# Two int8-activation, ternary-weight feed-forward layers with per-item adapters and depthwise convolution

A Trainium2 kernel in raw Bass, and a series of changes to it. Each change is traced through the code, then its result is given.

The kernel runs two layers over B items of 512 tokens, and a language id per item selects the adapter and normalisation weights, a second id per item the linear weights. Layer 0 works on pairs of 128-token tiles: `run` calls `slot` on each compute engine, and `in_slot` gives the pair for each pipeline stage, lagging by 0 to 3 slots, or one slot ahead for `coming`. SP issues the per-item loads and stores, PE does transposes and matmuls into PSUM, ACT rounds, evacuates and applies GELU and SiLU, DVE does statistics and scales, and Pool does rounding and small scale arithmetic. `seam` joins the layers and `slot2` runs layer 1, which reuses bytes of `xb` for `apad`, `y`, `ry` and part of `lowb`. Order between engines comes from explicit semaphores, whose wait targets mostly count pairs or items.

## The inputs

The reference program's inputs, by name, type and shape:

~~~text
x: float32 [8, 512, 256]
itok_B_0_8: int32 [8]
itok_B_0_7: int32 [8]
L0_cond_W1: float32 [10, 256, 64]
L0_cond_b1: float32 [10, 64]
L0_cond_W2: float32 [10, 64, 256]
L0_cond_b2: float32 [10, 256]
L0_cond_gamma: float32 [10, 256]
L0_cond_beta: float32 [10, 256]
L0_ffn_W1: float32 [1024, 256]
L0_ffn_b1: float32 [1024]
L0_ffn_W2: float32 [256, 1024]
L0_ffn_b2: float32 [256]
L1_cond_weight: float32 [8, 256, 256]
L1_cond_bias: float32 [8, 256]
L1_ffn_w1: float32 [1024, 256]
L1_ffn_conv_w: float32 [1024, 1, 3]
L1_ffn_conv_b: float32 [1024]
L1_ffn_w2: float32 [256, 1024]
~~~

## The kernel

This version passes the check below. Parts that the changes do not touch are left out, as marked.

~~~python
from contextlib import ExitStack
import numpy as np
import concourse.bass as bass
from concourse import mybir
ALU = mybir.AluOpType
ACT = mybir.ActivationFunctionType
AX_X = mybir.AxisListType.X
F32 = mybir.dt.float32
F16 = mybir.dt.float16
BF16 = mybir.dt.bfloat16
I32 = mybir.dt.int32
P = 128
OFFSET = 1536.0
ROUND = float(3 << 22) + 0x6600
QMAX = 127.0
QEPS = 1e-5
LN_EPS = 1e-5
def build_program(nc, t):
    B, S, D = t["x"].shape
    H = t["w1a"].shape[1]
    A = t["cw1"].shape[2]
    L = t["cw1"].shape[0]
    NS = t["cwl1"].shape[0]
    KD = D // P
    KH = H // P
    TB = S // P
    PAIRS = B * TB // 2
    NW = float(H * D)
    assert TB == 4 and KD == 2 and KH == 8 and S == 512 and A == 64 and B % 2 == 0
    with ExitStack() as ctx:
        def sb(name, shape, dt=F32):
            return ctx.enter_context(nc.sbuf_tensor(name, shape, dt))
        def sem(name):
            return ctx.enter_context(nc.semaphore(name))
        def sems(name, n):
            return [sem(f"{name}{k}") for k in range(n)]
        def wait(eng, s, n):
            if isinstance(n, int) and n <= 0:
                return
            eng.wait_ge(s, n)
        psum = ctx.enter_context(nc.psum_tensor("banks", [P, 8, 512], F32))
        def bank(k, n=1):
            return psum[:, k, :] if n == 1 else psum[:, k:k + n, :]
        def bank16(k, dt):
            return psum[:, k, :].bitcast(dt)
# ... lines 46 to 50 left out
        ids_sb = sb("ids_sb", [1, 2 * B], I32)
        raw_all = sb("raw_all", [P, 4, KD * H])
        raw = [raw_all[:, n, :] for n in range(4)]
        tern = [sb(f"tern{n}", [P, KD * H], BF16) for n in range(4)]
        wsum = sb("wsum", [P, 4])
        ws = sb("ws", [P, 4])
        thr = sb("thr", [P, 4])
        nthr = sb("nthr", [P, 4])
        iws = sb("iws", [P, 4])
        bias9b = sb("bias9b", [9, H], BF16)
        b1c = sb("b1c", [P, KH])
        b1rest = [sb(f"b1rest{k}", [P, KH]) for k in range(3)]
        b1parts = sb("b1parts", [P, 3, KH], BF16)
        b2f = sb("b2f", [P, D])
        taps = sb("taps", [P, KH, 3])
        convb = sb("convb", [P, KH])
        w_up0 = tern[0][:, :].rearrange("p (k h) -> p k h", k=KD)
        w_dn0 = tern[1][:, :].rearrange("p (k d) -> p k d", k=KH)
        w_up1 = tern[2][:, :].rearrange("p (k h) -> p k h", k=KD)
        w_dn1 = tern[3][:, :].rearrange("p (k d) -> p k d", k=KH)
        xtok = sb("xtok", [P, TB, D])
        xT = sb("xT", [P, KD, S])
        cw1 = sb("cw1_sb", [P, KD, A])
        cb1 = sb("cb1_sb", [A, 1])
        cw2 = sb("cw2_sb", [A + 1, D])
        gam = sb("gam", [P, D])
        bet = sb("bet", [P, D])
        hT = sb("hT", [A + 1, S])
        xx = sb("xx", [P, 2, D])
        stats = sb("stats", [P, 2, 6])
        mv = sb("mv", [P, 2, 2])
        vare = sb("vare", [P, 2])
        rstd = sb("rstd", [P, 2])
        zg = sb("zg", [P, 2, D])
        z = [sb(f"z{k}", [P, 2, D]) for k in range(2)]
        amz = sb("amz", [P, 2])
        sz = sb("sz", [P, 2])
        qsz = [sb(f"qsz{k}", [P, 2]) for k in range(2)]
        dqz = [sb(f"dqz{k}", [P, 2]) for k in range(2)]
        rz = sb("rz", [P, 2, D])
        qshi = sb("qshi", [P, 2], BF16)
        qsr1 = sb("qsr1", [P, 2])
        qsmid = sb("qsmid", [P, 2], BF16)
        qsr2 = sb("qsr2", [P, 2])
        qc = sb("qc", [P, 2, 3, 3], BF16)
        qT = [sb(f"qT{k}", [P, 2, KD, P], BF16) for k in range(2)]
        qcT = [sb(f"qcT{k}", [9, 2, P], BF16) for k in range(2)]
        g1 = [sb(f"g1_{k}", [P, H]) for k in range(2)]
        am1 = [sb(f"am1_{k}", [P, 1]) for k in range(2)]
        s1 = [sb(f"s1_{k}", [P, 1]) for k in range(2)]
        qs1 = [sb(f"qs1_{k}", [P, 1]) for k in range(2)]
        dq1 = [[sb(f"dq1_{r}_{k}", [P, 1]) for k in range(2)] for r in range(2)]
        r1 = [sb(f"r1_{k}", [P, H]) for k in range(2)]
        q1T = [sb(f"q1T{k}", [P, KH, P], BF16) for k in range(2)]
        xb = sb("xb", [P, PAIRS, 2, D])
        lowb = 2 * [r1[0][:, :].bitcast(BF16)] + [xb[:, 0:2, :, :].rearrange("p n a d -> p (n a d)").bitcast(BF16)]
# ... lines 107 to 109 left out
        BANK_W = [7, 1, 7, 1]
# ... lines 111 to 114 left out
        s_raw = sems("s_raw", 4)
        s_wsum = sem("s_wsum")
        s_wtot = sem("s_wtot")
        s_wsc = sem("s_wsc")
        s_low = sem("s_low")
        s_tern = sems("s_tern", 4)
        s_b1 = sem("s_b1")
        s_b1dram = sem("s_b1dram")
        s_b9 = sem("s_b9")
        s_ids = sem("s_ids")
        s_ldT = sem("s_ldT")
        s_ldx = sem("s_ldx")
        s_ldw2 = sem("s_ldw2")
        s_ldgb = sem("s_ldgb")
        s_hmm = sem("s_hmm")
        s_relu = sem("s_relu")
        s_admm = sem("s_admm")
        s_xx = sem("s_xx")
        s_stats = sem("s_stats")
# ... lines 134 to 138 left out
        s_amz = sem("s_amz")
        s_sz = sem("s_sz")
        s_qsz = sem("s_qsz")
        s_dqz = sem("s_dqz")
        s_rz = sem("s_rz")
# ... lines 144 to 160 left out
        scratch = nc.dram_tensor("x_after_layer0", (B, P, TB, D), F32, kind="Internal").ap()
        b1_scratch = nc.dram_tensor("b1_parts", (3, P, KH), BF16, kind="Internal").ap()
        xb_flat = xb[:, :, :, :].rearrange("p n a d -> p (n a d)")
        x2 = [sb(f"x2_{k}", [P, TB, D]) for k in range(2)]
        wl1 = [sb(f"wl1_{k}", [P, KD, D]) for k in range(2)]
        bl1 = [sb(f"bl1_{k}", [P, D]) for k in range(2)]
        x2T = sb("x2T", [P, TB, KD, P])
        SP2 = S + 2
        Y0 = KH * SP2
        y = xb_flat[:, Y0:Y0 + TB * D].rearrange("p (t d) -> p t d", t=TB)
        amy = sb("amy", [P, TB])
        sy = sb("sy", [P, TB])
        qsy = sb("qsy", [P, TB])
        dqy = sb("dqy", [P, TB])
        ry = xb_flat[:, Y0 + TB * D:Y0 + 2 * TB * D].rearrange("p (t d) -> p t d", t=TB)
        yT = [sb(f"yT{k}", [P, KD, S], BF16) for k in range(2)]
        dqb = [sb(f"dqb{k}", [P, S]) for k in range(2)]
        apad = xb_flat[:, 0:Y0].rearrange("p (f s) -> p f s", f=KH)
        low3 = xb_flat[:, Y0 + 2 * TB * D:Y0 + 3 * TB * D].bitcast(BF16)
        lowb = lowb + [low3]
        conv = [raw_all[:, 2 * k:2 * k + 2, :].rearrange("p a (f s) -> p (a f) s", s=S) for k in range(2)]
# ... lines 182 to 190 left out
        KT = KH // 2
# ... lines 192 to 199 left out
        p_amy = sem("p_amy")
        p_sy = sem("p_sy")
        p_qsy = sem("p_qsy")
        p_dqy = sem("p_dqy")
        p_ry = sems("p_ry", 2)
        p_yT = sem("p_yT")
# ... lines 206 to 226 left out
        def in_slot(i, sp, lag, n):
            k = sp - lag
            if isinstance(i, int) and not 0 <= 2 * i + k < n:
                return None
            return 2 * i + k, k % 2, i + (k - k % 2) // 2
        def item(ap, n):
            return ap[bass.ds(n, 1)].squeeze(0)
        def pair(n):
            return n, n % 2, n // 2
        def on(op, b, *k):
            if 0 <= b < B:
                op(b, *k)
        def run(slot, seam, slot2, eng, after=()):
            for k in range(6):
                slot(k // 2, k % 2)
                if k in after:
                    after[k]()
            with eng.Fori(3, B - 1) as i:
                slot(i, 0)
                slot(i, 1)
            slot(B - 1, 0)
            slot(B - 1, 1)
            seam()
            for s in range(1, B + 3):
                slot2(s)
        x_tiles = t["x"].rearrange("b (t p) d -> b p t d", p=P)
        xT_tiles = t["xT"].rearrange("(k p) (b s) -> b p k s", p=P, b=B)
        cw1_all = t["cw1"].rearrange("l (k p) a -> l p k a", p=P)
        out_tiles = t["out"].rearrange("b (t p) d -> b t p d", p=P)
        wl_all = t["cwl1"].rearrange("l (k p) o -> l p k o", p=P)
        block = ctx.enter_context(nc.Block())
        @block.sync
        def _(sp):
            sp.dma_start(ids_sb[:, 0:B], t["ids0"]).then_inc(s_ids, 16)
            sp.dma_start(ids_sb[:, B:2 * B], t["ids1"]).then_inc(s_ids, 16)
            sp.wait_ge(s_ids, 32)
            def language(b):
                return sp.value_load(ids_sb[0:1, bass.ds(b, 1)], min_val=0, max_val=L - 1)
            def load_adapter_in(b):
                wait(sp, s_hmm, b)
                wait(sp, s_relu, b)
                lang = language(b)
                sp.dma_start(xT[:, :, :], item(xT_tiles, b)).then_inc(s_ldT, 16)
                sp.dma_start(cw1[:, :, :], item(cw1_all, lang)).then_inc(s_ldT, 16)
                sp.dma_start(cb1[:, :], item(t["cb1"], lang)).then_inc(s_ldT, 16)
            def load_tokens(b, s):
                lang = language(b)
# ... lines 274 to 277 left out
                wait(sp, s_xb, s)
                sp.dma_start(xtok[:, :, :], item(x_tiles, b)).then_inc(s_ldx, 16)
                wait(sp, s_z, s)
                sp.dma_start(gam[:, :], t["gamma"][bass.ds(lang, 1), :].to_broadcast([P, D])).then_inc(s_ldgb, 16)
                sp.dma_start(bet[:, :], t["beta"][bass.ds(lang, 1), :].to_broadcast([P, D])).then_inc(s_ldgb, 16)
            def slot(i, sp_):
                if not isinstance(i, int) or 0 <= i < B - 1:
                    if sp_ == 0:
                        load_adapter_in(i + 1)
                    else:
                        load_tokens(i + 1, 2 * i + 2)
                if (c := in_slot(i, sp_, 3, PAIRS)):
                    n, par, h = c
                    sp.wait_ge(s_x1[1], n + 1)
                    sp.dma_start(item(scratch, h)[:, 2 * par:2 * par + 2, :], x1[par][:, :, :]) \
                        .then_inc(s_st1[par], 16)
# ... lines 294 to 312 left out
            def slot2(s):
                on(load2, s + 1)
                on(store2, s - 3)
                on(load_residual, s - 1)
            load_adapter_in(0)
            load_tokens(0, 0)
            sp.wait_ge(s_b1, 6)
            sp.dma_start(b1_scratch.rearrange("j p k -> p j k"), b1parts[:, :, :]).then_inc(s_b1dram, 16)
            sp.wait_ge(s_b1dram, 16)
            for i in range(3):
                sp.dma_start(bias9b[3 * i:3 * i + 3, :], b1_scratch.rearrange("j p k -> j (p k)")) \
                    .then_inc(s_b9, 16)
            slot(0, 0)
            slot(0, 1)
            slot(1, 0)
            slot(1, 1)
            with sp.Fori(2, B - 1) as i:
                slot(i, 0)
                slot(i, 1)
            slot(B - 1, 0)
            slot(B - 1, 1)
            load2(0)
            slot(B, 0)
            slot(B, 1)
            slot(B + 1, 0)
            for s in range(B + 3):
# ... lines 339 to 342 left out
        def _(act):
# ... lines 344 to 361 left out
            act.activation(idb[:, :], id32[:, :], ACT.Copy).then_inc(s_ident, 1)
            act.wait_ge(s_ldT, 48)
            load_weights(1)
            def slot(i, sp):
                a1, a2, b_, c_ = (in_slot(i, sp, lag, PAIRS) for lag in range(4))
                def round_z():
                    n, par, h = a2
                    act.wait_ge(s_qsz, n + 1)
                    wait(act, s_zT, n)
                    for k in range(2):
                        ins = act.activation(rz[:, k, :], z[par][:, k, :], ACT.Copy, scale=qsz[par][:, k:k + 1],
                                             bias=ROUND)
                    ins.then_inc(s_rz, 1)
                def untranspose_z():
                    n, par, h = a2
                    act.wait_ge(s_zT, n + 1)
                    wait(act, s_up[1], n - 1)
                    act.activation(qT[par][:, :, :, :].rearrange("p a k c -> p (a k c)"),
                                   bank16(BANK_QT, F16)[:, 0:512], ACT.Copy, bias=-OFFSET)
                    act.activation(qcT[par][:, :, :].rearrange("p a c -> p (a c)"),
                                   bank16(BANK_QT, BF16)[0:9, 512:768], ACT.Copy).then_inc(s_qT, 1)
                second = isinstance(i, int) and (i, sp) == (1, 0)
                coming = a1 if second else in_slot(i, sp, -1, PAIRS) if sp == 1 else None
                if isinstance(i, int) and (i, sp) == (0, 1):
                    coming = None
                if second:
                    if b_:
                        gelu(b_, 0)
                    if coming:
                        adapter_hidden(coming)
                    if a2:
                        round_z()
                        untranspose_z()
                    if b_:
                        gelu(b_, 1)
                    return
                if b_:
                    gelu(b_, 0)
                if c_:
                    untranspose(c_, 0)
                if a2:
                    round_z()
                if b_:
                    gelu(b_, 1)
                if c_:
                    untranspose(c_, 1)
                if a2:
                    untranspose_z()
                if coming:
                    adapter_hidden(coming)
            def adapter_hidden(a1):
                n, par, h = a1
                act.wait_ge(s_hmm, h + 1)
                act.wait_ge(s_ldT, 48 * (h + 1))
                wait(act, s_admm, n)
                act.activation(hT[0:A, :], bank(BANK_AD)[0:A, :], ACT.Relu, bias=cb1[:, 0:1]).then_inc(s_relu, 1)
            def gelu(b_, k):
# ... lines 419 to 422 left out
                act.activation(g1[k][:, :], bank(BANK_UP + 2 * k, 2), ACT.Gelu,
                               scale=dqz[par][:, k:k + 1]).then_inc(s_gelu[k], 1)
            def untranspose(c_, k):
                n, par, h = c_
# ... lines 427 to 444 left out
            def last_tap(b, f):
                act.wait_ge(p_a, KH * b + f + 1)
                if b == 0 and f == 0:
                    act.wait_ge(p_pad, 1)
                act.activation(bank(BANK_U + f % 2), apad[:, f, 2:S + 2], ACT.Copy,
# ... lines 450 to 464 left out
            def seam():
                slot(B, 0)
                gelu(pair(PAIRS - 1), 0)
                lead(0, 0)
                untranspose(pair(PAIRS - 2), 0)
                gelu(pair(PAIRS - 1), 1)
                lead(0, 1)
                untranspose(pair(PAIRS - 2), 1)
                untranspose(pair(PAIRS - 1), 0)
                untranspose(pair(PAIRS - 1), 1)
            def slot2(s):
                on(lead_scales, s - 1)
                on(round2, s - 3, 0)
                on(last_tap, s - 2, 6)
                on(silu, s - 3, 2)
                on(last_tap, s - 2, 7)
                on(lead_q, s - 1)
                on(lead, s, 0)
                on(untranspose2, s - 3, 0)
                on(last_tap, s - 1, 0)
                on(last_tap, s - 1, 1)
                on(silu, s - 3, 3)
                on(untranspose2, s - 3, 1)
                on(lead, s, 1)
                on(round2, s - 3, 2)
                on(last_tap, s - 1, 2)
                on(last_tap, s - 1, 3)
                on(silu, s - 2, 0)
                on(untranspose2, s - 3, 2)
                on(last_tap, s - 1, 4)
                on(last_tap, s - 1, 5)
                on(silu, s - 2, 1)
                on(untranspose2, s - 3, 3)
# ... lines 498 to 506 left out
        def _(pool):
            def pwait(s, n):
                if isinstance(n, int) and n <= 0:
                    return
                pool.wait_ge(s, n)
                if not isinstance(n, int):
                    pool.nop(nofuse=True)
            pool.memset(ones[:, :], 1.0).then_inc(s_ones, 1)
            pool.memset(nhalf[:, :], -0.5).then_inc(s_ident, 1)
            pool.wait_ge(s_const, 80)
            pool.wait_ge(s_ident, 2)
            def slot(i, sp):
                a1, a2, b_, c_ = (in_slot(i, sp, lag, PAIRS) for lag in range(4))
                def split_scales():
                    n, par, h = a2
                    wait(pool, s_zT, n)
                    pwait(s_qsz, n + 1)
                    q = qsz[par]
                    pool.tensor_copy(qshi[:, :], q[:, :]).then_inc(s_split[0], 1)
                    pool.wait_ge(s_split[0], n + 1)
                    pool.tensor_tensor(qsr1[:, :], q[:, :], qshi[:, :], ALU.subtract).then_inc(s_split[1], 1)
                    pool.tensor_copy(qc[:, :, 0, :], qshi[:, :].unsqueeze(2).to_broadcast([P, 2, 3]))
                    pwait(s_split[1], n + 1)
                    pool.tensor_copy(qsmid[:, :], qsr1[:, :]).then_inc(s_split[2], 1)
                    pool.wait_ge(s_split[2], n + 1)
                    pool.tensor_tensor(qsr2[:, :], qsr1[:, :], qsmid[:, :], ALU.subtract).then_inc(s_split[3], 1)
                    pool.tensor_copy(qc[:, :, 1, :], qsmid[:, :].unsqueeze(2).to_broadcast([P, 2, 3]))
                    pwait(s_split[3], n + 1)
                    pool.tensor_copy(qc[:, :, 2, :], qsr2[:, :].unsqueeze(2).to_broadcast([P, 2, 3])) \
                        .then_inc(s_qc, 1)
                def scale_of_up():
                    n, par, h = a2
                    if isinstance(i, int) and (i, sp) == (0, 1):
                        pool.wait_ge(s_wsc, 1)
                    pwait(s_gelu[1], n - 1)
                    pwait(s_qsz, n + 1)
                    pool.tensor_scalar(dqz[par][:, :], sz[:, :], ws[:, 0:1], 0.0, ALU.mult, ALU.add) \
                        .then_inc(s_dqz, 1)
                def inverse_deviation():
                    n, par, h = a1
                    pwait(s_mv, n + 1)
                    pool.tensor_scalar(vare[:, :], mv[:, :, 1], LN_EPS, 1.0, ALU.add, ALU.mult).then_inc(s_vare, 1)
                    pool.wait_ge(s_vare, n + 1)
                    pool.tensor_tensor(rstd[:, :], vare[:, :], nhalf[:, :], ALU.pow).then_inc(s_rstd, 1)
                def residual():
                    n, par, h = a1
                    pwait(s_ldx, 16 * (h + 1))
                    pool.tensor_tensor(xb[:, bass.ds(n, 1), :, :].squeeze(1), xtok[:, 2 * par:2 * par + 2, :],
                                       b2f[:, :].unsqueeze(1).to_broadcast([P, 2, D]), ALU.add).then_inc(s_xb, 1)
                if a2:
                    split_scales()
                if a1:
                    residual()
                if a2:
                    scale_of_up()
                if b_:
                    round1(b_, 0)
                if a1:
                    inverse_deviation()
                if b_:
                    round1(b_, 1)
            def round1(b_, k):
                n, par, h = b_
                wait(pool, s_t1[k], n)
                pwait(s_qs1[k], n + 1)
                pool.tensor_scalar(r1[k][:, :], g1[k][:, :], qs1[k][:, 0:1], ROUND, ALU.mult, ALU.add) \
                    .then_inc(s_r1[k], 1)
                pwait(s_x1[k], n - 1)
                pool.tensor_scalar(dq1[par][k][:, :], s1[k][:, :], ws[:, 1:2], 0.0, ALU.mult, ALU.add) \
                    .then_inc(s_dq1[k], 1)
            def round_y(b, k):
                wait(pool, p_yT, b)
                pool.wait_ge(p_qsy, b + 1)
                for j in (2 * k, 2 * k + 1):
                    ins = pool.tensor_scalar(ry[:, j, :], y[:, j, :], qsy[:, j:j + 1], ROUND, ALU.mult, ALU.add)
                ins.then_inc(p_ry[k], 1)
            def spread_of_up(b):
                wait(pool, p_bc, b)
                pool.wait_ge(p_sy, b + 1)
                pool.tensor_scalar(dqy[:, :], sy[:, :], ws[:, 2:3], 0.0, ALU.mult, ALU.add).then_inc(p_dqy, 1)
            def scale_of_down(b, k):
                wait(pool, p_o[k], b)
                pool.wait_ge(p_s2, TB * b + k + 1)
                pool.tensor_scalar(dq2[k][:, :], s2[k % 2][:, :], ws[:, 3:4], 0.0, ALU.mult, ALU.add) \
                    .then_inc(p_dq2, 1)
            def middle_tap(b, f):
                pool.wait_ge(p_a, KH * b + f + 1)
                pool.tensor_scalar(mid[f // 2 % 2][:, f % 2, :], apad[:, f, 1:S + 1], taps[:, f, 1:2],
                                   convb[:, f:f + 1], ALU.mult, ALU.add).then_inc(p_mid, 1)
            def tap_sum(b, q):
                c = conv[b % 2]
                pool.wait_ge(p_first, KH * b + 2 * q + 2)
                pool.wait_ge(p_mid, KH * b + 2 * q + 2)
                pool.tensor_tensor(c[:, 2 * q:2 * q + 2, :], c[:, 2 * q:2 * q + 2, :],
                                   mid[q % 2][:, :, :], ALU.add).then_inc(p_sum, 1)
            def round2(b, k):
                wait(pool, p_t2[(k + 2) % TB], b + 1 if k >= 2 else b)
                pool.wait_ge(p_qs2[k], b + 1)
                pool.tensor_scalar(r2[k % 2][:, :], g2[k % 2][:, :], qs2[k % 2][:, 0:1], ROUND,
                                   ALU.mult, ALU.add).then_inc(p_r2[k], 1)
            def seam():
                slot(B, 0)
                slot(B, 1)
                slot2(0)
            def slot2(s):
                on(middle_tap, s - 1, 3)
                on(round2, s - 3, 3)
                on(scale_of_down, s - 3, 3)
                on(tap_sum, s - 1, 1)
                on(spread_of_up, s)
                on(middle_tap, s - 1, 4)
                on(round_y, s, 1)
                on(round_y, s, 0)
                on(middle_tap, s - 1, 5)
                on(tap_sum, s - 1, 2)
                on(middle_tap, s - 1, 6)
                on(middle_tap, s - 1, 7)
                on(round2, s - 2, 1)
                on(scale_of_down, s - 2, 0)
                on(tap_sum, s - 1, 3)
                on(middle_tap, s, 0)
                on(scale_of_down, s - 2, 1)
                on(middle_tap, s, 1)
                on(scale_of_down, s - 2, 2)
                on(tap_sum, s, 0)
                on(middle_tap, s, 2)
            run(slot, seam, slot2, pool)
        @block.vector
        def _(dve):
            dve.memset(hT[A:A + 1, :], 1.0).then_inc(s_hone, 1)
            def weight_scale(n):
                dve.wait_ge(s_wtot, n + 1)
                dve.tensor_scalar(ws[:, n:n + 1], psum[:, BANK_W[n], n:n + 1], 1.0 / NW, QEPS, ALU.mult, ALU.max) \
                    .then_inc(s_wsc, 1)
                dve.wait_ge(s_wsc, 2 * n + 1)
                dve.tensor_scalar(thr[:, n:n + 1], ws[:, n:n + 1], 0.5, None, ALU.mult)
                dve.tensor_scalar(nthr[:, n:n + 1], ws[:, n:n + 1], -0.5, None, ALU.mult)
                dve.reciprocal(iws[:, n:n + 1], ws[:, n:n + 1]).then_inc(s_wsc, 1)
            def ternary(n):
                dve.wait_ge(s_wsc, 2 * n + 2)
# ... lines 647 to 649 left out
                dve.scalar_tensor_tensor(out=tern[n][:, :], in0=raw[n], scalar=thr[:, n:n + 1],
                                         in1=lowb[n], op0=ALU.is_gt, op1=ALU.subtract).then_inc(s_tern[n], 1)
            def bias_parts():
                n = [0]
# ... lines 654 to 660 left out
                hi, mid, low = (b1parts[:, j, :] for j in range(3))
                done(dve.tensor_scalar(full, b1c[:, :], iws[:, 0:1], None, ALU.mult))
                done(dve.tensor_copy(hi, full))
                done(dve.tensor_tensor(rest, full, hi, ALU.subtract))
# ... lines 665 to 667 left out
            def slot(i, sp):
                a1, a2, b_, c_ = (in_slot(i, sp, lag, PAIRS) for lag in range(4))
                def add_adapted():
                    n, par, h = a1
                    dve.wait_ge(s_admm, n + 1)
                    dve.wait_ge(s_ldx, 16 * (h + 1))
                    dve.tensor_tensor(xx[:, :, :], xtok[:, 2 * par:2 * par + 2, :],
                                      bank(BANK_AD).rearrange("p (a d) -> p a d", a=2), ALU.add).then_inc(s_xx, 1)
                def statistics():
                    n, par, h = a1
# ... lines 678 to 680 left out
                def mean_variance():
                    n, par, h = a1
                    dve.wait_ge(s_stats, n + 1)
                    dve.nop(nofuse=True)
                    dve.bn_aggr(mv[:, 0, :], stats[:, 0, :])
                    dve.bn_aggr(mv[:, 1, :], stats[:, 1, :]).then_inc(s_mv, 1)
                def centre():
# ... lines 688 to 690 left out
                    for k in range(2):
                        ins = dve.scalar_tensor_tensor(out=zg[:, k, :], in0=xx[:, k, :], scalar=mv[:, k, 0:1],
                                                       in1=gam[:, :], op0=ALU.subtract, op1=ALU.mult)
                    ins.then_inc(s_zg, 1)
                def normalise():
# ... lines 696 to 698 left out
                    wait(dve, s_rz, n - 1)
                    for k in range(2):
                        ins = dve.scalar_tensor_tensor(out=z[par][:, k, :], in0=zg[:, k, :],
                                                       scalar=rstd[:, k:k + 1], in1=bet[:, :],
                                                       op0=ALU.mult, op1=ALU.add)
                    ins.then_inc(s_z, 1)
                def absmax_z():
                    n, par, h = a1
                    dve.wait_ge(s_z, n + 1)
                    dve.tensor_reduce(amz[:, :], z[par][:, :, :], AX_X, ALU.max, apply_absolute_value=True) \
                        .then_inc(s_amz, 1)
                def scale_z():
                    n, par, h = a1
                    wait(dve, s_dqz, n)
                    dve.wait_ge(s_amz, n + 1)
                    dve.tensor_scalar(sz[:, :], amz[:, :], QEPS, 1.0 / QMAX, ALU.max, ALU.mult).then_inc(s_sz, 1)
                def inverse_z():
                    n, par, h = a1
                    wait(dve, s_qc, n - 1)
                    dve.wait_ge(s_sz, n + 1)
                    dve.reciprocal(qsz[par][:, :], sz[:, :]).then_inc(s_qsz, 1)
                if isinstance(i, int) and (i, sp) == (1, 0):
                    if b_:
                        absmax1(b_, 0)
                    if a1:
                        ternary(1)
                        add_adapted()
                    if b_:
                        scale1(b_, 0)
                    if a1:
# ... lines 729 to 779 left out
            def absmax1(b_, k):
                n, par, h = b_
                dve.wait_ge(s_gelu[k], n + 1)
                dve.tensor_reduce(am1[k][:, :], g1[k][:, :], AX_X, ALU.max, apply_absolute_value=True) \
                    .then_inc(s_am1[k], 1)
            def scale1(b_, k):
                n, par, h = b_
                dve.wait_ge(s_am1[k], n + 1)
                wait(dve, s_dq1[k], n)
                dve.tensor_scalar(s1[k][:, :], am1[k][:, :], QEPS, 1.0 / QMAX, ALU.max, ALU.mult) \
                    .then_inc(s_s1[k], 1)
            def inverse1(b_, k):
                n, par, h = b_
                wait(dve, s_r1[k], n)
                dve.wait_ge(s_s1[k], n + 1)
                dve.reciprocal(qs1[k][:, :], s1[k][:, :]).then_inc(s_qs1[k], 1)
            def final1(c_, k):
                n, par, h = c_
                dve.wait_ge(s_dn[k], n + 1)
                dve.wait_ge(s_xb, n + 1)
                wait(dve, s_st1[par], 16 * h)
                dve.wait_ge(s_dq1[k], n + 1)
                dve.scalar_tensor_tensor(out=x1[par][:, k, :], in0=bank(BANK_DN)[:, k * D:(k + 1) * D],
                                         scalar=dq1[par][k][:, 0:1], in1=xb[:, bass.ds(n, 1), k, :].squeeze(1),
                                         op0=ALU.mult, op1=ALU.add).then_inc(s_x1[k], 1)
            def pads():
                dve.wait_ge(s_tern[2], 1)
                dve.memset(apad[:, :, 0:1], 0.0)
                dve.memset(apad[:, :, S + 1:S + 2], 0.0).then_inc(p_pad, 1)
            def linear(b, k):
                par = b % 2
                dve.wait_ge(p_lin[k], b + 1)
                dve.wait_ge(p_ldw[par], 32 * (b // 2 + 1))
                wait(dve, p_ry[k], b)
                dve.tensor_tensor(y[:, 2 * k:2 * k + 2, :], bank(BANK_Y).rearrange("p (a d) -> p a d", a=2),
                                  bl1[par][:, :].unsqueeze(1).to_broadcast([P, 2, D]), ALU.add) \
                    .then_inc(p_y[k], 1)
            def absmax_y(b):
                dve.wait_ge(p_y[1], b + 1)
                dve.tensor_reduce(amy[:, :], y[:, :, :], AX_X, ALU.max, apply_absolute_value=True) \
                    .then_inc(p_amy, 1)
            def scale_y(b):
                wait(dve, p_dqy, b)
                dve.wait_ge(p_amy, b + 1)
                dve.tensor_scalar(sy[:, :], amy[:, :], QEPS, 1.0 / QMAX, ALU.max, ALU.mult).then_inc(p_sy, 1)
            def inverse_y(b):
                dve.wait_ge(p_sy, b + 1)
                wait(dve, p_ry[0], b)
                wait(dve, p_ry[1], b)
                dve.reciprocal(qsy[:, :], sy[:, :]).then_inc(p_qsy, 1)
            def dequant(b, f):
                dve.wait_ge(p_up, KH * b + f + 1)
                dve.wait_ge(p_bce, b + 1)
                wait(dve, p_mid, KH * (b - 1) + f + 1)
                dve.tensor_tensor(apad[:, f, 1:S + 1], bank(BANK_U + f % 2), dqb[b % 2][:, :], ALU.mult) \
                    .then_inc(p_a, 1)
            def first_tap(b, f):
                dve.wait_ge(p_last, KH * b + f + 1)
                dve.wait_ge(p_a, KH * b + f + 1)
                wait(dve, p_cT[TB - 1], b - 1)
                dve.scalar_tensor_tensor(out=conv[b % 2][:, f, :], in0=apad[:, f, 0:S],
                                         scalar=taps[:, f, 0:1], in1=bank(BANK_U + f % 2),
                                         op0=ALU.mult, op1=ALU.add).then_inc(p_first, 1)
            def absmax2(b, k):
                dve.wait_ge(p_silu[k], b + 1)
                dve.tensor_reduce(am2[k % 2][:, :], g2[k % 2][:, :], AX_X, ALU.max, apply_absolute_value=True) \
                    .then_inc(p_am2, 1)
            def scale2(b, k):
                n = TB * b + k + 1
                dve.wait_ge(p_am2, n)
                wait(dve, p_dq2, n - 2)
                dve.tensor_scalar(s2[k % 2][:, :], am2[k % 2][:, :], QEPS, 1.0 / QMAX, ALU.max, ALU.mult) \
                    .then_inc(p_s2, 1)
            def inverse2(b, k):
                dve.wait_ge(p_s2, TB * b + k + 1)
                wait(dve, p_r2[(k + 2) % TB], b + 1 if k >= 2 else b)
                dve.reciprocal(qs2[k % 2][:, :], s2[k % 2][:, :]).then_inc(p_qs2[k], 1)
            def final2(b, k):
                dve.wait_ge(p_dn[k], b + 1)
# ... lines 859 to 861 left out
                dve.scalar_tensor_tensor(out=o2[k % 2][:, :], in0=bank(BANK_D2)[:, (k % 2) * D:(k % 2 + 1) * D],
                                         scalar=dq2[k][:, 0:1], in1=xr[b % 2][:, k, :],
                                         op0=ALU.mult, op1=ALU.add).then_inc(p_o[k], 1)
            def seam():
                slot(B, 0)
                absmax1(pair(PAIRS - 1), 0)
                scale1(pair(PAIRS - 1), 0)
                inverse1(pair(PAIRS - 1), 0)
                linear(0, 0)
                final1(pair(PAIRS - 2), 0)
                absmax1(pair(PAIRS - 1), 1)
                scale1(pair(PAIRS - 1), 1)
                inverse1(pair(PAIRS - 1), 1)
                linear(0, 1)
                absmax_y(0)
                scale_y(0)
                inverse_y(0)
                final1(pair(PAIRS - 2), 1)
                ternary(2)
                pads()
                final1(pair(PAIRS - 1), 0)
                final1(pair(PAIRS - 1), 1)
                dequant(0, 0)
                dequant(0, 1)
                first_tap(0, 0)
# ... lines 887 to 926 left out
            def after_first():
                weight_scale(1)
# ... lines 929 to 936 left out
        def _(pe):
            def keep_busy(n):
                for _ in range(n):
                    pe.matmul(bank(BANK_UP + 3)[:, 0:P], ones[:, :], ones[:, :], start=True, stop=True)
            pe.wait_ge(s_ones, 1)
            def weight_total(n):
                pe.wait_ge(s_wsum, n + 1)
                wait(pe, s_wsc, 2 * n - 3)
                pe.matmul(psum[:, BANK_W[n], n:n + 1], ones[:, :], wsum[:, n:n + 1], start=True, stop=True) \
                    .then_inc(s_wtot, 1)
            def adapter_in(a1):
                n, par, h = a1
                pe.wait_ge(s_ldT, 48 * (h + 1))
                wait(pe, s_xx, n)
                for k in range(KD):
                    ins = pe.matmul(bank(BANK_AD)[0:A, :], cw1[:, k, :], xT[:, k, :],
                                    start=(k == 0), stop=(k == KD - 1))
                ins.then_inc(s_hmm, 1)
            def adapter_out(a1):
# ... lines 956 to 959 left out
                for k in range(2):
                    c = (2 * par + k) * P
                    ins = pe.matmul(bank(BANK_AD)[:, k * D:(k + 1) * D], hT[:, c:c + P], cw2[:, :],
                                    start=True, stop=True)
                ins.then_inc(s_admm, 1)
            def transpose_z(a2):
# ... lines 966 to 978 left out
            def up1(b_, k):
                n, par, h = b_
                q, c = qT[par], qcT[par]
                if isinstance(n, int) and (n, k) == (0, 0):
                    pe.wait_ge(s_tern[0], 1)
                    pe.wait_ge(s_b9, 48)
                pe.wait_ge(s_qT, n + 1)
                wait(pe, s_gelu[k], n)
                for m in range(2):
                    o = bank(BANK_UP + 2 * k + m)
                    for j in range(KD):
                        pe.matmul(o, q[:, k, j, :], w_up0[:, j, m * 512:(m + 1) * 512], start=(j == 0), stop=False)
                    ins = pe.matmul(o, c[:, k, :], bias9b[:, m * 512:(m + 1) * 512], start=False, stop=True)
                ins.then_inc(s_up[k], 1)
            def transpose1(c_, k):
                n, par, h = c_
                if isinstance(n, int) and (n, k) == (0, 0):
                    pe.wait_ge(s_tern[1], 1)
                    pe.wait_ge(s_wsc, 7)
                pe.wait_ge(s_r1[k], n + 1)
# ... lines 999 to 1012 left out
            def slot(i, sp):
                a1, a2, b_, c_ = (in_slot(i, sp, lag, PAIRS) for lag in range(4))
                second = isinstance(i, int) and (i, sp) == (1, 0)
                coming = a1 if second else in_slot(i, sp, -1, PAIRS) if sp == 1 else None
                if isinstance(i, int) and (i, sp) == (0, 1):
                    coming = None
                if second:
                    if b_:
                        up1(b_, 0)
                        up1(b_, 1)
                    if coming:
                        adapter_in(coming)
                    if a1:
                        adapter_out(a1)
                    if a2:
                        transpose_z(a2)
                    return
                if b_:
                    up1(b_, 0)
                if c_:
                    transpose1(c_, 0)
                if a1:
                    adapter_out(a1)
                if b_:
                    up1(b_, 1)
                if c_:
                    transpose1(c_, 1)
                if a2:
                    transpose_z(a2)
                if c_:
                    down1(c_, 0)
                if coming:
                    adapter_in(coming)
                if c_:
                    down1(c_, 1)
# ... lines 1048 to 1062 left out
            def linear(b, k):
                par = b % 2
                pe.wait_ge(p_xTe[k], b + 1)
                pe.wait_ge(p_ldw[par], 32 * (b // 2 + 1))
                if k == 0:
                    if b == 0:
                        pe.wait_ge(s_qT, PAIRS)
                    wait(pe, p_yTe, b)
                else:
                    pe.wait_ge(p_y[0], b + 1)
                for a in range(2):
                    for j in range(KD):
                        ins = pe.matmul(bank(BANK_Y)[:, a * D:(a + 1) * D], x2T[:, 2 * k + a, j, :],
                                        wl1[par][:, j, :], start=(j == 0), stop=(j == KD - 1))
                ins.then_inc(p_lin[k], 1)
# ... lines 1078 to 1088 left out
            def spread_scales(b):
                pe.wait_ge(p_dqy, b + 1)
                pe.wait_ge(p_xTe[1], b + 1)
                for k in range(TB):
# ... lines 1093 to 1095 left out
            def up(b, f):
                if b == 0 and f == 0:
                    pe.wait_ge(s_gelu[0], PAIRS)
                    pe.wait_ge(s_gelu[1], PAIRS)
                    pe.wait_ge(s_tern[2], 1)
                pe.wait_ge(p_yTe, b + 1)
                wait(pe, p_first, KH * b + f - 1)
# ... lines 1103 to 1127 left out
            def down2(b, k):
                if b == 0 and k == 0:
                    pe.wait_ge(s_x1[1], PAIRS)
                    pe.wait_ge(s_tern[3], 1)
                pe.wait_ge(p_q2T[k], b + 1)
                if k == 0:
# ... lines 1134 to 1140 left out
            def seam():
                slot(B, 0)
                up1(pair(PAIRS - 1), 0)
                transpose_x(0, 0)
                transpose1(pair(PAIRS - 2), 0)
                up1(pair(PAIRS - 1), 1)
                linear(0, 0)
                transpose_x(0, 1)
                transpose1(pair(PAIRS - 2), 1)
                down1(pair(PAIRS - 2), 0)
                linear(0, 1)
                down1(pair(PAIRS - 2), 1)
                transpose1(pair(PAIRS - 1), 0)
                spread_scales(0)
                transpose1(pair(PAIRS - 1), 1)
                transpose_y(0)
                down1(pair(PAIRS - 1), 0)
                down1(pair(PAIRS - 1), 1)
            def slot2(s):
                on(transpose_x, s, 0)
                on(transpose2, s - 3, 0)
                on(transpose_conv, s - 3, 3)
                on(up, s - 1, 0)
                on(up, s - 1, 1)
                on(linear, s, 0)
                on(transpose2, s - 3, 1)
                on(transpose_x, s, 1)
                on(down2, s - 3, 0)
                on(up, s - 1, 2)
                on(up, s - 1, 3)
                on(linear, s, 1)
                on(transpose_conv, s - 2, 0)
                on(transpose2, s - 3, 2)
                on(down2, s - 3, 1)
                on(up, s - 1, 4)
                on(up, s - 1, 5)
                on(transpose_conv, s - 2, 1)
                on(transpose2, s - 3, 3)
                on(down2, s - 3, 2)
                on(spread_scales, s)
                on(up, s - 1, 6)
                on(transpose_conv, s - 2, 2)
                on(up, s - 1, 7)
                on(transpose_y, s)
                on(down2, s - 3, 3)
# ... lines 1186 to 1196 left out
def kernel(x, itok_B_0_8, itok_B_0_7, L0_cond_W1, L0_cond_b1, L0_cond_W2, L0_cond_b2, L0_cond_gamma,
# ... lines 1198 to 1201 left out
    def lay(a):
        return np.ascontiguousarray(a)
    x = np.asarray(x)
    B, S, D = x.shape
# ... lines 1206 to 1230 left out
    for name, a in arrays.items():
        t[name] = nc.dram_tensor(f"in_{name}", a.shape, mybir.dt.from_np(a.dtype), kind="ExternalInput").ap()
    t["out"] = nc.dram_tensor("out_y", (B, S, D), F32, kind="ExternalOutput").ap()
# ... lines 1234 to 1237 left out
~~~

## The check

Each version is built for the chip and then run in the instruction-level simulator with its race detector on. The run must end, and the outputs must be finite and agree with the reference within bounds. A version can fail by a data race (a PSUM bank conflict among them), a semaphore race, a deadlock, NaN or inf, wrong values, a read of memory that it has not written, or a refusal by the build. The simulator fills memory that was never written with NaN and refuses most reads of bytes that still belong to an earlier tile.

## Change 1, to the kernel above

~~~diff
--- before.py
+++ after.py
@@ -57,7 +57,7 @@
         thr = sb("thr", [P, 4])
         nthr = sb("nthr", [P, 4])
         iws = sb("iws", [P, 4])
-        bias9b = sb("bias9b", [9, H], BF16)
+        bias9b = sb("bias9b", [P, H], BF16)
         b1c = sb("b1c", [P, KH])
         b1rest = [sb(f"b1rest{k}", [P, KH]) for k in range(3)]
         b1parts = sb("b1parts", [P, 3, KH], BF16)
@@ -83,8 +83,8 @@
         rstd = sb("rstd", [P, 2])
         zg = sb("zg", [P, 2, D])
         z = [sb(f"z{k}", [P, 2, D]) for k in range(2)]
-        amz = sb("amz", [P, 2])
-        sz = sb("sz", [P, 2])
+        amz = sb("amz", [P, 2, 2])[:, :, 0]
+        sz = sb("sz", [P, 2, 2])[:, :, 0]
         qsz = [sb(f"qsz{k}", [P, 2]) for k in range(2)]
         dqz = [sb(f"dqz{k}", [P, 2]) for k in range(2)]
         rz = sb("rz", [P, 2, D])
@@ -94,7 +94,7 @@
         qsr2 = sb("qsr2", [P, 2])
         qc = sb("qc", [P, 2, 3, 3], BF16)
         qT = [sb(f"qT{k}", [P, 2, KD, P], BF16) for k in range(2)]
-        qcT = [sb(f"qcT{k}", [9, 2, P], BF16) for k in range(2)]
+        qcT = [sb(f"qcT{k}", [P, 2, P], BF16) for k in range(2)]
         g1 = [sb(f"g1_{k}", [P, H]) for k in range(2)]
         am1 = [sb(f"am1_{k}", [P, 1]) for k in range(2)]
         s1 = [sb(f"s1_{k}", [P, 1]) for k in range(2)]
@@ -121,6 +121,7 @@
         s_b1 = sem("s_b1")
         s_b1dram = sem("s_b1dram")
         s_b9 = sem("s_b9")
+        s_b9z = sem("s_b9z")
         s_ids = sem("s_ids")
         s_ldT = sem("s_ldT")
         s_ldx = sem("s_ldx")
@@ -168,8 +169,8 @@
         SP2 = S + 2
         Y0 = KH * SP2
         y = xb_flat[:, Y0:Y0 + TB * D].rearrange("p (t d) -> p t d", t=TB)
-        amy = sb("amy", [P, TB])
-        sy = sb("sy", [P, TB])
+        amy = sb("amy", [P, TB, 2])[:, :, 0]
+        sy = sb("sy", [P, TB, 2])[:, :, 0]
         qsy = sb("qsy", [P, TB])
         dqy = sb("dqy", [P, TB])
         ry = xb_flat[:, Y0 + TB * D:Y0 + 2 * TB * D].rearrange("p (t d) -> p t d", t=TB)
@@ -241,7 +242,7 @@
                 slot(k // 2, k % 2)
                 if k in after:
                     after[k]()
-            with eng.Fori(3, B - 1) as i:
+            for i in range(3, B - 1):
                 slot(i, 0)
                 slot(i, 1)
             slot(B - 1, 0)
@@ -319,6 +320,7 @@
             sp.wait_ge(s_b1, 6)
             sp.dma_start(b1_scratch.rearrange("j p k -> p j k"), b1parts[:, :, :]).then_inc(s_b1dram, 16)
             sp.wait_ge(s_b1dram, 16)
+            sp.wait_ge(s_b9z, 3)
             for i in range(3):
                 sp.dma_start(bias9b[3 * i:3 * i + 3, :], b1_scratch.rearrange("j p k -> j (p k)")) \
                     .then_inc(s_b9, 16)
@@ -326,7 +328,7 @@
             slot(0, 1)
             slot(1, 0)
             slot(1, 1)
-            with sp.Fori(2, B - 1) as i:
+            for i in range(2, B - 1):
                 slot(i, 0)
                 slot(i, 1)
             slot(B - 1, 0)
@@ -375,10 +377,12 @@
                 def untranspose_z():
                     n, par, h = a2
                     act.wait_ge(s_zT, n + 1)
+                    if isinstance(n, int) and n < 2:
+                        act.wait_ge(s_b9z, 3)
                     wait(act, s_up[1], n - 1)
                     act.activation(qT[par][:, :, :, :].rearrange("p a k c -> p (a k c)"),
                                    bank16(BANK_QT, F16)[:, 0:512], ACT.Copy, bias=-OFFSET)
-                    act.activation(qcT[par][:, :, :].rearrange("p a c -> p (a c)"),
+                    act.activation(qcT[par][0:9, :, :].rearrange("p a c -> p (a c)"),
                                    bank16(BANK_QT, BF16)[0:9, 512:768], ACT.Copy).then_inc(s_qT, 1)
                 second = isinstance(i, int) and (i, sp) == (1, 0)
                 coming = a1 if second else in_slot(i, sp, -1, PAIRS) if sp == 1 else None
@@ -513,6 +517,9 @@
                     pool.nop(nofuse=True)
             pool.memset(ones[:, :], 1.0).then_inc(s_ones, 1)
             pool.memset(nhalf[:, :], -0.5).then_inc(s_ident, 1)
+            pool.memset(bias9b[:, :], 0.0).then_inc(s_b9z, 1)
+            for k in range(2):
+                pool.memset(qcT[k][:, :, :], 0.0).then_inc(s_b9z, 1)
             pool.wait_ge(s_const, 80)
             pool.wait_ge(s_ident, 2)
             def slot(i, sp):
@@ -540,7 +547,7 @@
                         pool.wait_ge(s_wsc, 1)
                     pwait(s_gelu[1], n - 1)
                     pwait(s_qsz, n + 1)
-                    pool.tensor_scalar(dqz[par][:, :], sz[:, :], ws[:, 0:1], 0.0, ALU.mult, ALU.add) \
+                    pool.tensor_scalar(dqz[par][:, :], sz, ws[:, 0:1], 0.0, ALU.mult, ALU.add) \
                         .then_inc(s_dqz, 1)
                 def inverse_deviation():
                     n, par, h = a1
@@ -583,7 +590,7 @@
             def spread_of_up(b):
                 wait(pool, p_bc, b)
                 pool.wait_ge(p_sy, b + 1)
-                pool.tensor_scalar(dqy[:, :], sy[:, :], ws[:, 2:3], 0.0, ALU.mult, ALU.add).then_inc(p_dqy, 1)
+                pool.tensor_scalar(dqy[:, :], sy, ws[:, 2:3], 0.0, ALU.mult, ALU.add).then_inc(p_dqy, 1)
             def scale_of_down(b, k):
                 wait(pool, p_o[k], b)
                 pool.wait_ge(p_s2, TB * b + k + 1)
@@ -705,7 +712,7 @@
                 def absmax_z():
                     n, par, h = a1
                     dve.wait_ge(s_z, n + 1)
-                    dve.tensor_reduce(amz[:, :], z[par][:, :, :], AX_X, ALU.max, apply_absolute_value=True) \
+                    dve.tensor_reduce(amz, z[par][:, :, :], AX_X, ALU.max, apply_absolute_value=True) \
                         .then_inc(s_amz, 1)
                 def scale_z():
                     n, par, h = a1
@@ -816,17 +823,17 @@
                     .then_inc(p_y[k], 1)
             def absmax_y(b):
                 dve.wait_ge(p_y[1], b + 1)
-                dve.tensor_reduce(amy[:, :], y[:, :, :], AX_X, ALU.max, apply_absolute_value=True) \
+                dve.tensor_reduce(amy, y[:, :, :], AX_X, ALU.max, apply_absolute_value=True) \
                     .then_inc(p_amy, 1)
             def scale_y(b):
                 wait(dve, p_dqy, b)
                 dve.wait_ge(p_amy, b + 1)
-                dve.tensor_scalar(sy[:, :], amy[:, :], QEPS, 1.0 / QMAX, ALU.max, ALU.mult).then_inc(p_sy, 1)
+                dve.tensor_scalar(sy, amy, QEPS, 1.0 / QMAX, ALU.max, ALU.mult).then_inc(p_sy, 1)
             def inverse_y(b):
                 dve.wait_ge(p_sy, b + 1)
                 wait(dve, p_ry[0], b)
                 wait(dve, p_ry[1], b)
-                dve.reciprocal(qsy[:, :], sy[:, :]).then_inc(p_qsy, 1)
+                dve.reciprocal(qsy[:, :], sy).then_inc(p_qsy, 1)
             def dequant(b, f):
                 dve.wait_ge(p_up, KH * b + f + 1)
                 dve.wait_ge(p_bce, b + 1)
~~~

This change widens `bias9b` and `qcT` to 128 zeroed partitions, makes `amz`, `sz`, `amy` and `sy` stride-2 views, and replaces the `Fori` loops with Python loops. Two things are to be checked: whether the Pool memsets of `bias9b` and `qcT` finish before rows 0:9 are filled and `up1` reads all rows, and whether the unrolled slots keep every wait and count of the `Fori` bodies.

`pool.memset(bias9b[:, :], 0.0)` and the two `qcT` memsets stand ahead of Pool's `pool.wait_ge(s_const, 80)`, and each adds 1 to `s_b9z`. SP has `sp.wait_ge(s_b9z, 3)` before the three `bias9b` loads, and ACT waits for the same 3 at pairs 0 and 1 before it writes `qcT[par][0:9, :, :]`. Three is the total, so it means all three memsets. `up1` waits for `s_b9` at 48, which is three loads of 16, and for `s_qT` at n + 1, both posted behind those waits. Rows 9 to 127 are zero in both operands, so the longer contraction adds nothing.

In `run`, i goes from 3 to B - 2, as the `Fori` did. Pair numbers span 2i - 3 to 2i + 2, hence 3 to 2B - 2, inside `PAIRS` = 2B, so `in_slot` never returns None. Targets such as n - 1 stay positive, so `wait` and `pwait` skip none; for an integer `pwait` drops its `pool.nop`, which posts no semaphore. SP's loop from 2 has targets of 2 and more. The stride-2 views are written and read through the same elements.

Verdict: it passes the check.

Result: the version passed the check.

## Change 2, on top of change 1

This one passes the check and is taken as given; a later change starts from it.

~~~diff
--- before.py
+++ after.py
@@ -718,12 +718,12 @@
                     n, par, h = a1
                     wait(dve, s_dqz, n)
                     dve.wait_ge(s_amz, n + 1)
-                    dve.tensor_scalar(sz[:, :], amz[:, :], QEPS, 1.0 / QMAX, ALU.max, ALU.mult).then_inc(s_sz, 1)
+                    dve.tensor_scalar(sz, amz, QEPS, 1.0 / QMAX, ALU.max, ALU.mult).then_inc(s_sz, 1)
                 def inverse_z():
                     n, par, h = a1
                     wait(dve, s_qc, n - 1)
                     dve.wait_ge(s_sz, n + 1)
-                    dve.reciprocal(qsz[par][:, :], sz[:, :]).then_inc(s_qsz, 1)
+                    dve.reciprocal(qsz[par][:, :], sz).then_inc(s_qsz, 1)
                 if isinstance(i, int) and (i, sp) == (1, 0):
                     if b_:
                         absmax1(b_, 0)
~~~

## Change 3, to the kernel above

~~~diff
--- before.py
+++ after.py
@@ -121,6 +121,7 @@
         s_b1 = sem("s_b1")
         s_b1dram = sem("s_b1dram")
         s_b9 = sem("s_b9")
+        s_b9z = sem("s_b9z")
         s_ids = sem("s_ids")
         s_ldT = sem("s_ldT")
         s_ldx = sem("s_ldx")
@@ -168,8 +169,8 @@
         SP2 = S + 2
         Y0 = KH * SP2
         y = xb_flat[:, Y0:Y0 + TB * D].rearrange("p (t d) -> p t d", t=TB)
-        amy = sb("amy", [P, TB])
-        sy = sb("sy", [P, TB])
+        amy = sb("amy", [P, TB, 2])[:, :, 0]
+        sy = sb("sy", [P, TB, 2])[:, :, 0]
         qsy = sb("qsy", [P, TB])
         dqy = sb("dqy", [P, TB])
         ry = xb_flat[:, Y0 + TB * D:Y0 + 2 * TB * D].rearrange("p (t d) -> p t d", t=TB)
@@ -237,15 +238,10 @@
             if 0 <= b < B:
                 op(b, *k)
         def run(slot, seam, slot2, eng, after=()):
-            for k in range(6):
+            for k in range(2 * B):
                 slot(k // 2, k % 2)
                 if k in after:
                     after[k]()
-            with eng.Fori(3, B - 1) as i:
-                slot(i, 0)
-                slot(i, 1)
-            slot(B - 1, 0)
-            slot(B - 1, 1)
             seam()
             for s in range(1, B + 3):
                 slot2(s)
@@ -259,6 +255,8 @@
         def _(sp):
             sp.dma_start(ids_sb[:, 0:B], t["ids0"]).then_inc(s_ids, 16)
             sp.dma_start(ids_sb[:, B:2 * B], t["ids1"]).then_inc(s_ids, 16)
+            sp.dma_start(xT[:, :, :], xT_tiles[0]).then_inc(s_ldT, 16)
+            sp.dma_start(xtok[:, :, :], x_tiles[0]).then_inc(s_ldx, 16)
             sp.wait_ge(s_ids, 32)
             def language(b):
                 return sp.value_load(ids_sb[0:1, bass.ds(b, 1)], min_val=0, max_val=L - 1)
~~~

This change unrolls `run` fully, makes `amy` and `sy` stride-2 views, declares `s_b9z`, and adds early SP loads of `xT` and `xtok` that increment `s_ldT` and `s_ldx`. Two things are to be checked: whether the unrolled slots match the `Fori` sequence, and whether the waits on `s_ldT` and `s_ldx` still mean that every load into `xT`, `cw1`, `cb1` and `xtok` has landed.

`for k in range(2 * B)` calls `slot` for i from 0 to B - 1, both halves in order. The replaced code covered 0 to 2, then 3 to B - 2 in the `Fori`, then B - 1. In that middle range pair numbers lie between 3 and 2B - 2, inside `PAIRS` = 2B, so the sequence matches.

The new `sp.dma_start(xT[:, :, :], xT_tiles[0])` is issued before `sp.wait_ge(s_ids, 32)`, which counts only the id loads. `load_adapter_in(0)` then calls `wait(sp, s_hmm, b)` and `wait(sp, s_relu, b)` with b = 0, and `wait` returns at `n <= 0`. The second load into `xT` follows with no wait on `s_ldT`. The Trainium skill's DMA page says that two DMAs on one queue need not complete their writes in order, so the two writes of `xT` race.

The repeated `xtok` load comes later, in `load_tokens(0, 0)`. Both `xT` loads carry equal bytes, but the counts are wrong on a chip too: `residual` at h = 1 wants `s_ldx` at 32, which two loads of item 0 supply.

Verdict: it fails with a data race.

Result: the version failed with a data race.

~~~text
RaceCondition: Single-core race (core 0)
WRITE(xT) without proper synchronization with prior op WRITE(xT) that updates s_ldT to 16, but this WRITE only waited on s_ldT >= 0. Both are SDMA packets (numbered per (queue, engine) ring, over the whole run, in the order their producers registered them): prior is packets on HWDGE queue of SP (qSPDynamicHW) engines 0,1,2,3,4,5,6,7,8,9,10,11,12,13,14,15 (#2 on engine 0); current is packets on HWDGE queue of SP (qSPDynamicHW) engines 0,1,2,3,4,5,6,7,8,9,10,11,12,13,14,15 (#4 on engine 0): same ring (engine 0), but no packet from #2 up to (not including) #4 carries DMB or WB, and a bit on the l [cut]
[cut]
~~~

## Change 4, on top of change 2

~~~diff
--- before.py
+++ after.py
@@ -320,7 +320,6 @@
             sp.wait_ge(s_b1, 6)
             sp.dma_start(b1_scratch.rearrange("j p k -> p j k"), b1parts[:, :, :]).then_inc(s_b1dram, 16)
             sp.wait_ge(s_b1dram, 16)
-            sp.wait_ge(s_b9z, 3)
             for i in range(3):
                 sp.dma_start(bias9b[3 * i:3 * i + 3, :], b1_scratch.rearrange("j p k -> j (p k)")) \
                     .then_inc(s_b9, 16)
@@ -328,7 +327,7 @@
             slot(0, 1)
             slot(1, 0)
             slot(1, 1)
-            for i in range(2, B - 1):
+            with sp.Fori(2, B - 1) as i:
                 slot(i, 0)
                 slot(i, 1)
             slot(B - 1, 0)
~~~

This change removes the SP wait on `s_b9z` before the three loads into `bias9b`, and turns SP's middle slot loop back into a `Fori`. Two things are to be checked: whether the Pool memset of `bias9b` is still ordered before the DMAs that write rows 0 to 8, and whether the `Fori` body issues the same loads, stores and waits with a register index as with integers.

Pool's `pool.memset(bias9b[:, :], 0.0)` covers all 128 partitions and signals only `s_b9z`. The sole remaining waiter on `s_b9z` is ACT in `untranspose_z`. Before its three loads into rows 0 to 8, SP waits for `s_b1` at 6 and `s_b1dram` at 16, which cover `b1parts` and its copy in DRAM. Going back from `b1parts`, `bias_parts` on DVE uses `iws`, `weight_scale` waits for `s_wtot`, and PE posts that after `pe.wait_ge(s_ones, 1)`. `s_ones` is posted by the memset of `ones`, which stands before the `bias9b` memset in Pool's stream.

The Trainium skill's GPSIMD page says that completion gates what waits on that instruction's own semaphore. Completion of `ones` says nothing of a later memset, so the DMA writes of `bias9b` race the memset.

In the `Fori`, i runs from 2 to B - 2. A register index skips no wait, and the integer targets were already 2 and more. `in_slot` gives pairs 1 to 2B - 6, so the body is equal. A late memset would erase bias rows that `up1` reads.

Verdict: it fails with a data race.

Result: the version failed with a data race.

~~~text
RaceCondition: Single-core race (core 0)
WRITE(bias9b) without proper synchronization with prior op WRITE(bias9b) which is Pool instruction #7, but this WRITE is only synchronized with Pool instructions through #5. The current op is SDMA packets on HWDGE queue of SP (qSPDynamicHW) engines 0,1,2 (#11 on engine 0).
Prior Instruction I-1442 :  PL Memset out=[dt.bfloat16@bias9b_set:[[1024, 128], [1, 1024]]] mode=Const constant=0  update:S[s_b9z]++1
Current Instruction I-100 :  SP DMACopy wait:S[s_b1dram]>=16 out=[dt.bfloat16@bias9b_set:[[1024, 3], [1, 1024]]] in=[dt.bfloat16@b1_parts_set:[[1024, 3], [1, 1024]]] queue=qSPDynamicHW mode=Copy oob_is_err=True cce_op=AluOpType.bypass single_packet=False ant_dge_precooked=True  update:S[s_b9]+=16
~~~

## Change 5, to the kernel above

~~~diff
--- before.py
+++ after.py
@@ -803,7 +803,6 @@
                                          scalar=dq1[par][k][:, 0:1], in1=xb[:, bass.ds(n, 1), k, :].squeeze(1),
                                          op0=ALU.mult, op1=ALU.add).then_inc(s_x1[k], 1)
             def pads():
-                dve.wait_ge(s_tern[2], 1)
                 dve.memset(apad[:, :, 0:1], 0.0)
                 dve.memset(apad[:, :, S + 1:S + 2], 0.0).then_inc(p_pad, 1)
             def linear(b, k):
~~~

This change removes the wait on `s_tern[2]` at the start of `pads`, so its memsets of the `apad` edge columns follow `ternary(2)` with no semaphore wait of their own. Two things are to be checked: whether the read of `lowb[2]` by `ternary(2)` is ordered before the writes to the `xb` bytes that `apad` shares, and whether earlier `final1` reads of those `xb` bytes are also ordered before them.

`lowb[2]` is `xb[:, 0:2, :, :]` seen as bf16, which is the first 1024 fp32 elements of each `xb` row. `ternary(2)` reads it as `in1=lowb[n]`, and that instruction posts `s_tern[2]`. In `seam`, `pads()` is the next call. `apad` starts at element 0 of `xb_flat` with rows of 514, so its first memset writes elements 0 and 514 of that span, and the second writes 513. Nothing now stands between the read and the first memset. The Trainium skill's Vector engine page says that the drain after an instruction is no data-visibility fence, and that a next instruction which is not held starts earlier. The memset's write of `xb` is therefore unordered with the read by `ternary(2)`: a race.

`apad` ends at element 4112, inside pair 8, and `low3` ends at 7184, so `xb` needs B of 8 or more. `final1(pair(PAIRS - 2), k)` waits for `s_dq1[k]`, which Pool posts after `s_x1[k]` reaches `PAIRS` - 3. Pairs 0 to `PAIRS` - 4 are then read, and those reads are ordered.

Verdict: it fails with a data race.

Result: the version failed with a data race.

~~~text
RaceCondition: Single-core race (core 0)
WRITE(xb) without proper synchronization with prior op READ(xb) which is DVE instruction #352, but this WRITE is only synchronized with DVE instructions through #351.
Prior Instruction I-2768 : DVE TensorScalarPtr wait:S[s_low]>=3 out=[dt.bfloat16@tern2_set:[[2048, 128], [1, 2048]]] in=[dt.float32@raw_all_set+4096:[[8192, 128], [1, 2048]], dt.float32@thr_set+2:[[4, 128], [1, 1]], dt.bfloat16@xb_set:[[16384, 128], [1, 2048]]] op0=AluOpType.is_gt reverse0=False op1=AluOpType.subtract reverse1=False apply_transpose=False is_tensor_scalar_addr=False is_scalar_tensor_tensor=True is_tensor_tensor_scan=False negate_second_output=False  update:S[s_tern2]++1
Current Instruction I-2769 : DVE Memset out=[dt.float32@xb_set:[[8192, 128], [514, 8]]] mode=Const constant=0 
~~~
